# A change to a kernel

A Trainium2 kernel in raw Bass. Each change is traced through the code before it is run; then its result is given, and at the end why.

## The inputs

From the reference program:

~~~python
kernel_name = 'mk_gnn_ffn_d1_gnn_r8_ab3d14'
~~~

The reference program's inputs, by name, type and shape:

~~~text
x: float32 [12500, 256]
src: int32 [212500]
dst: int32 [212500]
L0_gnn_W: float32 [256, 256]
L0_gnn_att_src: float32 [4, 64]
L0_gnn_att_dst: float32 [4, 64]
L0_gnn_bias: float32 [256]
L0_gnn_ln_gamma: float32 [256]
L0_gnn_ln_beta: float32 [256]
L0_ffn_Wr: float32 [256, 8]
L0_ffn_br: float32 [8]
L0_ffn_W1: float32 [8, 256, 512]
L0_ffn_b1: float32 [8, 512]
L0_ffn_W2: float32 [8, 512, 256]
L0_ffn_b2: float32 [8, 256]
L0_ffn_gamma: float32 [256]
L0_ffn_beta: float32 [256]
~~~

## The kernel

This version passes the check below. Parts that the changes do not touch are left out, as marked.

~~~python
from contextlib import ExitStack
import math
import concourse.bass as bass
from concourse import mybir
F32 = mybir.dt.float32
BF16 = mybir.dt.bfloat16
I16 = mybir.dt.int16
I32 = mybir.dt.int32
U32 = mybir.dt.uint32
ALU = mybir.AluOpType
ACT = mybir.ActivationFunctionType
X = mybir.AxisListType.X
P = 128
TILES = 14
EARLY = 10
ACT_TILES = 4
# ... lines 17 to 24 left out
RING = 4
# ... lines 26 to 32 left out
GROUP = 512
# ... lines 34 to 43 left out
class At:
    def __init__(self, k, mul, off):
        self.k, self.mul, self.off = k, mul, off
    def number(self, lead=0):
        return self.k * self.mul + (self.off + lead)
    def slot(self, lead=0, ring=None):
        return (self.off + lead) % (ring or self.mul)
    def landed(self, dmas, lead=0, ring=None):
        ring = ring or self.mul
        return self.k * (16 * dmas * (self.mul // ring)) + 16 * dmas * ((self.off + lead) // ring + 1)
class Ticks:
    def __init__(self, sem, names, back):
        self.sem, self.names, self.back, self.at = sem, names.split(), back, 0
# ... lines 57 to 61 left out
    def value(self, name, at, lead=0):
        n = len(self.names)
        return at.k * (n * at.mul) + ((at.off + lead + self.back) * n + self.names.index(name) + 1)
    def wait(self, eng, name, at, lead=0):
        eng.wait_ge(self.sem, self.value(name, at, lead))
# ... lines 67 to 74 left out
        self.at = self.names.index(ahead[0]) if ahead else 0
# ... lines 76 to 82 left out
        self.at = n if then else 0
def build(nc, x, src_t, dst, W, att_src, att_dst, g_bias, g_gamma, g_beta, Wr, br, W1, b1, W2, b2,
          f_gamma, f_beta, out, N, E):
    D = x.shape[1]
    H, C = att_src.shape
    NE, _, F = W1.shape
    KD, KF = D // P, F // P
    chunks, STEPS, BLOCKS, GROUPS = sizes(N, E)
# ... lines 91 to 93 left out
    TW = AD + H
# ... lines 95 to 104 left out
    QB = GROUP // P
# ... lines 106 to 114 left out
    with ExitStack() as ctx:
        def sb(name, shape, dt=F32):
            return ctx.enter_context(nc.sbuf_tensor(name, shape, dt))
        def sem(name):
            return ctx.enter_context(nc.semaphore(name))
        bank = [ctx.enter_context(nc.psum_tensor(f"bank{i}", [P, 512], F32)) for i in range(8)]
# ... lines 121 to 129 left out
        ones = sb("ones", [P, P])
# ... lines 131 to 209 left out
        wr_sb = sb("wr_sb", [P, KD, NE])
        rt = sb("rt", [1, 16, NE])
        top_i = sb("top_i", [1, NE], U32)
        top_ii = sb("top_ii", [1, NE], I32)
        wtop = sb("wtop", [P, 2])
        b1_sb = sb("b1_sb", [P, 2, KF])
        b2_sb = sb("b2_sb", [P, 2, D])
        b2_w = sb("b2_w", [P, D])
        fst = sb("fst", [P, QB, 6])
        fmv = sb("fmv", [P, QB, 2])
        ft = sb("ft", [P, QB])
        fv = sb("fv", [P, QB])
        fh = sb("fh", [P, QB])
        fq = sb("fq", [P, QB])
        flat_msg = msg[:, :, :, :].rearrange("p a t c -> p (a t c)")
        flat_rows = rows[:, :, :, :].rearrange("p a t c -> p (a t c)")
        flat_oh = oh[:, :, :, :].rearrange("p a t n -> p (a t n)")
        def part(flat, at, *shape):
            names = "abcd"[:len(shape)]
            assert at + math.prod(shape) <= flat.shape[1]
            return flat[:, at:at + math.prod(shape)].rearrange(
                f"p ({' '.join(names)}) -> p {' '.join(names)}", **dict(zip(names, shape)))
        n_in, n_row, n_xT = PAIR_RING * 2 * D, PAIR_RING * 2 * TW, 4 * KD * P
        x_in = part(flat_msg, 0, PAIR_RING, 2, D)
        row_out = part(flat_msg, n_in, PAIR_RING, 2, TW)
        xT = part(flat_msg, n_in + n_row, 2, 2, KD, P)
        w_att = part(flat_msg, n_in + n_row + n_xT, KD, 2, D)
        hT = part(flat_msg, 0, 2 * KF, GROUP)
        fxn = part(flat_msg, 2 * TILES * HC1 - 3 * QB * D, 3, QB, D)
        assert 2 * TILES * HC1 - 3 * QB * D >= max(TILES * HC1, 2 * KF * GROUP)
        slot_size, n_w = TILES * TW, 2 * KD * F
        EP = chunks * TILES
        wide = flat_rows[:, 0:EP].bitcast(I32)
        x_idx = flat_oh[:, 0:chunks * TILES].bitcast(I32)
        assert 2 * EP <= GATHERS * TW
        x_parts = [slice(i, min(i + X_BATCH, chunks)) for i in range(0, chunks, X_BATCH)]
        x_ring = X_SLOT * (RING - 1) // X_BATCH
        slot_parts = X_SLOT // X_BATCH
# ... lines 248 to 262 stand in the diff
        s_x = [sem(f"s_x{i}") for i in range(PAIR_RING)]
        s_tab = [sem(f"s_tab{i}") for i in range(PAIR_RING)]
        s_pad = sem("s_pad")
        s_sched = sem("s_sched")
        s_wide = sem("s_wide")
        s_narrow = sem("s_narrow")
# ... lines 269 to 272 left out
        s_win = [sem(f"s_win{i}") for i in range(RING)]
        s_xidx = sem("s_xidx")
        s_xrow = [sem(f"s_xrow{i}") for i in range(x_ring)]
        s_xsrc = [sem(f"s_xsrc{i}") for i in range(x_ring)]
        s_xrest = sem("s_xrest")
        s_xe = [sem(f"s_xe{i}") for i in range(2)]
# ... lines 279 to 285 stand in the diff
        s_stored = sem("s_stored")
        s_const = sem("s_const")
        s_pool = sem("s_pool")
        s_setup = sem("s_setup")
        s_once = sem("s_once")
        s_exp = sem("s_exp")
# ... lines 292 to 294 left out
        s_sp_held = sem("s_sp_held")
# ... lines 296 to 299 left out
        MSGS = [f"msg{i}" for i in range((TILES - ACT_TILES) // 2)]
        dve2 = Ticks(sem("dve2"), """
# ... lines 302 to 306 left out
        act2 = Ticks(sem("act2"), """oh_b* we we_act carry msgs0 ln2 y2 asrc^ msgs rexp acc carried nT oh* xrow xT wself selfm ln1 y1 xln xrstd""", 6)
        pe2 = Ticks(sem("pe2"), "nodemax* agg lT^ nT xrow xT lastT^ turned^ expand* carry half", 6)
        fin = At(0, 1, 0)
# ... lines 310 to 312 left out
        HID = [f"h{i}" for i in range(2 * KF)]
        def each(name, n=4):
            return " ".join(f"{name}_{i}" for i in range(n))
# ... lines 316 to 323 left out
        psX = [bank[i][:, :].rearrange("p (b k n) -> p b k n", b=2, k=KD) for i in (0, 1)]
        psH = [bank[i][:, 0:D + 2 * H] for i in (2, 3, 6, 7)]
        psW = bank[4][:, 0:D + 2 * H]
        psS = bank[5]
        psT, psR, psM = bank[0][0:SR, 0:P], bank[0][:, P:P + SR], bank[0][:, P + SR:P + 4 * SR]
        psO = [bank[i][:, :].bitcast(BF16)[:, 0:TILES // 2 * P] for i in (1, 2)]
        psE = bank[3][:, 0:3 * 2 * H * TILES]
        psA = bank[4][:, 0:HC1]
        psC = bank[5][0:1, 0:AW]
        psXT = [bank[5][:, 320:320 + P], bank[6][:, 328:328 + P]]
        psXR = bank[6][:, 64:64 + D + H]
        psV = bank[6][:, 0:TILES * H].rearrange("p (t h) -> p t h", h=H)
        psN = bank[7][:, 0:KD * (P + 1)].rearrange("p (k n) -> p k n", k=KD)
        psU = [bank[i][:, :] for i in range(PF)]
        psAl, psGa = [u[:, 0:HG] for u in psU], [u[:, HG:] for u in psU]
        psBe = [bank[i][:, :].rearrange("p (m n) -> p m n", m=2) for i in (4, 5)]
        psY = [bank[i][:, :].rearrange("p (q d) -> p q d", d=D) for i in (6, 7)]
        N_ATT = 3
        N_WX = N_ATT + 1
        N_LOWS = N_WX + 10
        N_DIAG = N_LOWS + 1 + 2 * 9 + 4
# ... lines 345 to 354 stand in the diff
        block = ctx.enter_context(nc.Block())
        def row(v):
            return v.rearrange("(a d) -> a d", a=1)
        def head_cols(ap):
            return ap.rearrange("p (h c) -> p h c", h=H)
        def over(ap, n):
            return ap.unsqueeze(len(ap.shape)).to_broadcast([*ap.shape, n])
        def hold(eng, counted, at=None):
            if at is None or not isinstance(at.k, int):
                eng.sem_inc(counted, 1)
        def four(k, step):
            for j in range(RING):
                step(At(k, RING, j + 1), -2, 5)
        def far_rounds(eng, total, step, long=False, left=0):
            end = left * RING + 3
            with eng.If(total > SURE * RING + 3):
                with eng.Fori(SURE - left, (STEPS - 3) // RING - left, WALK) as far:
                    with eng.If(far * RING + end < total):
                        with nc.Fori(far, far + WALK, engines=[eng.engine], hint_back_edge=long) as k:
# ... lines 374 to 376 left out
        def walk(eng, total, step, long=False, **final):
            early = eng.value_load(tot_i[0:1, 1:2], min_val=(SURE - 1) * RING + 3, max_val=STEPS - RING)
            for j in range(-4, 1):
                step(At(0, RING, j), -j, 5)
            for n in range(1, (SURE - 1) * RING + 1):
                step(At(0, RING, n), -2, 5)
            far_rounds(eng, total, step, long, left=1)
            for j in range(RING):
                step(At(early // RING, RING, j + 1), -2, 5, **(final if j == RING - 1 else {}))
        def among(lo, hi):
            return [lo <= lag <= hi for lag in (-2, -1, 0, 1, 2, 3, 4, 5)]
        def behind(total):
            return [At(total // RING, RING, j) for j in (1, 2, 3)]
        def each_pair(begin, end):
            return [At(p // PAIR_RING, PAIR_RING, p % PAIR_RING) for p in range(begin, end)]
        def pair_ahead(c):
            return (c - X_AHEAD) * PAIRS // chunks
        def stage(c):
            c = (c + x_turn * X_BATCH) % (x_ring * X_BATCH)
            return (c // X_SLOT + 1) * slot_size + c % X_SLOT * D
        def parts_of(slot):
            return [len(x_parts) - x_ring + (slot - 1) * slot_parts + j for j in range(slot_parts)]
        def x_rows_out(part):
            return (x_src.rearrange("(q i) d -> q (i d)", i=chunks)[:, part.start * D:part.stop * D],
                    flat_rows[:, bass.ds(stage(part.start), (part.stop - part.start) * D)])
# ... lines 402 to 411 left out
        def steps_to_run(eng):
            eng.wait_ge(s_setup, N_SETUP)
            return eng.value_load(tot_i[0:1, 0:1], min_val=SURE * RING + 3, max_val=STEPS)
        @block.sync
        def _(sp):
            sp.dma_start(wx[:, :, 0:D], W.rearrange("(k p) n -> p k n", p=P)).then_inc(s_w, 16)
            def load_pair(at, lead):
                sp.dma_start(x_in[:, at.slot(lead), :, :],
                             x[bass.ds(at.number(lead) * PAIR, PAIR), :].rearrange("(p b) d -> p b d", b=2))\
                  .then_inc(s_x[at.slot(lead)], 16)
            for b in range(3):
                load_pair(At(0, PAIR_RING, 0), b)
            sp.wait_ge(s_setup, 1)
# ... lines 425 to 427 left out
            for i, v in enumerate((g_bias, g_gamma, g_beta)):
                sp.dma_start(g_aff[:, i, :], row(v).to_broadcast([P, D])).then_inc(s_aff, 16)
            sp.dma_start(wr_sb[:, :, :], Wr.rearrange("(k p) e -> p k e", p=P)).then_inc(s_fwr, 16)
            sp.dma_start(rt[:, 0, :], row(br)).then_inc(s_fwr, 16)
            def store_pair(at, lead):
                p1_act.wait(sp, "lg1", at, lead)
                hold(sp, s_sp_held, at)
                sp.dma_start(table[bass.ds(at.number(lead) * PAIR, PAIR), :].rearrange("(p b) c -> p b c", b=2),
                             row_out[:, at.slot(lead), :, :]).then_inc(s_tab[at.slot(lead)], 16)
            def store_x(i):
                landed = sum(p.stop - p.start for p in x_parts[i % x_ring:i + 1:x_ring])
                sp.wait_ge(s_xrow[i % x_ring], 16 * landed)
                hold(sp, s_sp_held)
                sp.dma_start(*x_rows_out(x_parts[i])).then_inc(s_xsrc[i % x_ring], 16)
            def pair(at, more, stores=True):
                if more:
                    p1_pe.wait(sp, "T*", at, -2)
                    hold(sp, s_sp_held, at)
                    p1_dve.wait(sp, "stats*", at, -2)
                    hold(sp, s_sp_held, at)
# ... lines 448 to 464 left out
            def load_edges(at):
                slot = at.slot(1)
                c = entry(1, at, 5, chunks - 1)
                sp.dma_start(idx[slot][:, :], src_t[bass.ds(c * P, P), :]).then_inc(s_idx[slot], 16)
            def load_dst(slot, c):
                sp.dma_start(dst_s[:, slot, :], dst16.rearrange("(t o e) -> t o e", o=1, e=P)
                             [bass.ds(c * TILES, TILES), :, :].to_broadcast([TILES, R5, P])).then_inc(s_dst[slot], 16)
                sp.dma_start(dst_b[:, slot, :], dst16.rearrange("(a e) -> a e", e=CHUNK)
                             [bass.ds(c, 1), :].to_broadcast([P, CHUNK])).then_inc(s_dst[slot], 16)
            def load_window(at, lead):
                slot = at.slot(lead)
                w = entry(0, at, lead, N)
                sp.dma_start(tab_w[:, slot, :], table[bass.ds(w, P), :]).then_inc(s_win[slot], 16)
                sp.dma_start(x_w[:, slot, :], x[bass.ds(w, P), :]).then_inc(s_win[slot], 16)
            def store_xn(at, slot):
                w = entry(0, at, 0, N)
                sp.dma_start(xn_rows[bass.ds(w, P), :], xn[:, slot, :]).then_inc(s_xn, 16)
                sp.dma_start(xn_cols[:, :, bass.ds(w, P)].rearrange("k p n -> p k n"), xn_t[:, slot, :, :])\
                  .then_inc(s_xn, 16)
            def load_x(slot, c):
                sp.dma_start(xe[:, slot, :], x_src[bass.ds(c * P, P), :]).then_inc(s_xe[slot], 16)
            def step(at, lo, hi):
                before, prev, own, ahead, far, to_row, to_turn, to_load = among(lo, hi)
                if to_load:
                    dve2.wait(sp, "xstat", at, -1)
                    hold(sp, s_sp_held, at)
                    pe2.wait(sp, "xT", at, -1)
                    hold(sp, s_sp_held, at)
                    load_x(at.slot(5, 2), entry(1, at, 5, chunks - 1))
                if ahead:
                    sp.wait_ge(s_rows[at.slot(1)], rows_landed(at, 1))
                    hold(sp, s_sp_held, at)
                    load_edges(at)
                if far:
                    dve2.wait(sp, "ohT^", at)
                    hold(sp, s_sp_held, at)
                    load_dst(at.slot(0, 2), entry(1, at, 4, chunks - 1))
                if prev:
                    sp.wait_ge(s_mid, at.k * (16 * RING) + 16 * (at.off + 1))
                    hold(sp, s_sp_held, at)
                if prev:
                    dve2.wait(sp, "xmid", at)
                    hold(sp, s_sp_held, at)
                    w = entry(0, at, -1, N)
                    sp.dma_start(x_mid[bass.ds(w, P), :], x_o[:, at.slot(-1, 2), 0:D]).then_inc(s_mid, 16)
                    if ahead:
                        load_window(at, 3)
                if before:
                    sp.wait_ge(s_xn, at.k * (32 * RING) + 32 * (at.off + 1))
                    hold(sp, s_sp_held, at)
                    dve2.wait(sp, "xn", at)
                    hold(sp, s_sp_held, at)
                    act2.wait(sp, "nT", at)
                    hold(sp, s_sp_held, at)
                    store_xn(At(at.k, at.mul, at.off - 2), at.slot(0, 2))
# ... lines 520 to 527 left out
            hold(sp, s_sp_held)
# ... lines 529 to 531 left out
            for j in range(RING):
                pairs(IDX_AT[j], IDX_AT[j + 1])
                c = sp.value_load(step_tab[0:1, 1, TAB_LEAD + j:TAB_LEAD + j + 1], min_val=0, max_val=chunks - 1)
                sp.dma_start(idx[j][:, :], src_t[bass.ds(c * P, P), :]).then_inc(s_idx[j], 16)
# ... lines 536 to 539 left out
            for i, p in enumerate(x_parts):
# ... lines 541 to 543 left out
            hold(sp, s_sp_held)
            for j in range(2):
                load_dst(j, sp.value_load(step_tab[0:1, 1, TAB_LEAD + j:TAB_LEAD + j + 1], min_val=0, max_val=chunks - 1))
            x_left(sp, range(len(x_parts) - x_ring, len(x_parts)))
            load_x(0, sp.value_load(step_tab[0:1, 1, TAB_LEAD:TAB_LEAD + 1], min_val=0, max_val=chunks - 1))
# ... lines 549 to 551 left out
            def loop_step(at, lo, hi):
                step(at, lo, hi)
                if lo >= 1:
                    load_window(At(0, RING, 0), RING - lo)
                if lo == 1:
                    for i, v in enumerate((f_gamma, f_beta)):
# ... lines 558 to 561 left out
                    for r, n in col_pads:
                        sp.dma_start(xn_cols[:, :, r:r + n].rearrange("k p n -> p k n"),
                                     zeros[:, 0:n].unsqueeze(1).to_broadcast([P, KD, n])).then_inc(s_pad, 16)
                if lo == 0:
                    sp.wait_ge(s_pad, 16 * (2 * len(pads) + len(col_pads)))
                    hold(sp, s_sp_held, at)
            walk(sp, total, loop_step)
            ahead_of_last, last, over_last = behind(total)
            step(ahead_of_last, -2, 0)
            def load_rows(at, lead, to, rows_of):
                sp.dma_start(to[:, at.slot(lead), :, :],
                             rows_of[bass.ds(at.number(lead) * GROUP, GROUP), :].rearrange("(q p) d -> p q d", p=P))\
                  .then_inc(s_fx[at.slot(lead)], 16)
            def load_cols(at, lead):
                sp.dma_start(fxT[:, at.slot(lead), :, :],
                             xn_cols[:, :, bass.ds(at.number(lead) * GROUP, GROUP)].rearrange("k p n -> p k n"))\
                  .then_inc(s_fx[at.slot(lead)], 16)
            def load_group(at, lead):
                load_cols(at, lead)
                load_rows(at, lead, fxn, xn_rows)
                load_rows(at, lead, fx, x_mid)
            dve2.wait(sp, MSGS[-1], last, -2)
            hold(sp, s_sp_held)
            act2.wait(sp, "msgs", last, -2)
# ... lines 586 to 591 stand in the diff
            for g in range(2):
                load_cols(At(0, 3, 0), g)
                load_rows(At(0, 3, 0), g, fxn, xn_rows)
            step(over_last, -2, -1)
            fin_act.wait(sp, "nT", fin)
            hold(sp, s_sp_held)
            sp.wait_ge(s_xn, (total + 2) * 32)
            hold(sp, s_sp_held)
            store_xn(last, 0)
            for slot in range(RING):
                for sem_, n in ((s_idx, (total + (RING - 1 + RING - 1 - slot)) // RING * 16),
                                (s_win, (total + (1 + RING - 1 - slot)) // RING * 32)):
                    sp.wait_ge(sem_[slot], n)
                    hold(sp, s_sp_held)
            for slot in range(2):
                sp.wait_ge(s_dst[slot], (total + (1 + 2 - slot)) // 2 * 32)
                hold(sp, s_sp_held)
                sp.wait_ge(s_xe[slot], (total + (RING - slot)) // 2 * 16)
                hold(sp, s_sp_held)
# ... lines 611 to 620 stand in the diff
                sp.dma_start(w2_sb[:, i, :, :],
                             W2[bass.ds(e, 1), :, :].rearrange("o (k p) f -> p (o k) f", p=P)).then_inc(s_fw2, 16)
                sp.dma_start(b2_sb[:, i, :], b2[bass.ds(e, 1), :].to_broadcast([P, D])).then_inc(s_fw2, 16)
            sp.wait_ge(s_mid, (total + 2) * 16)
            hold(sp, s_sp_held)
            sp.wait_ge(s_xn, (total + 3) * 32)
            hold(sp, s_sp_held)
            sp3.credit(sp)
            with sp.Fori(0, (GROUPS - 1) // 6) as k:
                for j in range(6):
                    at3, at2 = At(k * 2, 3, j), At(k * 3, 2, j)
                    dve3.wait(sp, "out", at2, -1)
                    hold(sp, s_sp_held)
                    load_group(at3, 2)
                    dve3.wait(sp, "out", at2)
                    hold(sp, s_sp_held)
                    sp.dma_start(out[bass.ds(at2.number() * GROUP, GROUP), :].rearrange("(q p) d -> p q d", p=P),
                                 fo[:, at2.slot(), :, :]).then_inc(s_stored, 16)
                    sp.wait_ge(s_stored, at2.k * 32 + 16 * (j + 1))
                    hold(sp, s_sp_held)
                    sp3.skip(sp, ["stored"], at2)
            last = At(0, 2, GROUPS - 1)
            dve3.wait(sp, "out", last)
            hold(sp, s_sp_held)
            tail = [(r, min(P, N - r)) for r in range((GROUPS - 1) * GROUP, N, P)]
            for q, (r, n) in enumerate(tail):
                sp.dma_start(out[r:r + n, :], fo[0:n, last.slot(), q, :]).then_inc(s_stored, 16)
            sp.wait_ge(s_stored, 16 * (GROUPS - 1 + len(tail)))
            for j in range(3):
                sp.wait_ge(s_fx[j], 48 * len([g for g in range(GROUPS + 1) if g % 3 == j]))
        @block.gpsimd
        def _(pool):
            pool.iota(iota_col[:, :], [[0, 1]], base=0, channel_multiplier=1,
                      allow_small_or_imprecise_dtypes=True).then_inc(s_const, 1)
            pool.memset(ones[:, :], 1.0).then_inc(s_const, 1)
# ... lines 656 to 662 left out
            def gather_x(c):
# ... lines 664 to 669 left out
                pool.indirect_dma_start(flat_rows[:, bass.ds(stage(c), D)], None, x,
                                        bass.IndirectOffsetOnAxis(ap=x_idx[:, c * TILES + GATHERS:(c + 1) * TILES], axis=0),
# ... lines 672 to 682 left out
            def gather(at, lo, hi, repeated=False, cell=0, tiles=GATHERS):
# ... lines 684 to 691 left out
                if not first_row:
                    act2.wait(pool, "msgs", at, -3)
                    hold(pool, s_granted, at)
                    dve2.wait(pool, MSGS[-1], at, -3)
# ... lines 696 to 703 left out
                for t in range(GATHERS):
# ... lines 705 to 709 left out
                    if t < tiles:
                        n = LAST_ROWS if tiles < GATHERS and t == tiles - 1 else P
                        pool.indirect_dma_start(rows[0:n, slot, t, :], None, table,
                                                bass.IndirectOffsetOnAxis(ap=idx[slot][0:n, t:t + 1], axis=0),
                                                bounds_check=None, oob_is_err=False).then_inc(s_rows[slot], 16)
            for n in range(-4, SURE * RING + 1):
                gather(At(0, RING, n), -n if n < 1 else -2, 5)
# ... lines 717 to 720 left out
            pool.wait_ge(s_once, 4)
            for g in range(GROUPS - 1):
                at, at3 = At(0, 2, g), At(0, 3, g)
                b11, b21 = [fxT[:, at3.slot(), k, 0:HG] for k in range(KD)]
                b12, b22 = [fxT[:, at3.slot(), k, HG:] for k in range(KD)]
                pool.wait_ge(s_fx[at3.slot()], at3.landed(3))
# ... lines 727 to 734 left out
        def _(pe):
# ... lines 736 to 750 left out
            pe.wait_ge(s_setup, N_ATT)
            for k in range(KD):
                mm = pe.matmul(psW[:, D:], ones[:, :], wx[:, k, D:], start=(k == 0), stop=(k == KD - 1))
            mm.then_inc(s_once, 1)
            pe.wait_ge(s_setup, N_WX)
# ... lines 756 to 771 left out
            pe.wait_ge(s_setup, N_LOWS)
            pe.matmul(psS[:, 0:256], ones[0:1, :], lows[0:1, 1, :], start=True, stop=True)
            pe.matmul(psS[:, 256:512], ones[0:1, :], lows[0:1, 2, :], start=True, stop=True).then_inc(s_once, 1)
            pairs(SCHED_AT[0], SCHED_AT[1])
            pe.wait_ge(s_setup, N_DIAG)
# ... lines 777 to 780 left out
            mm.then_inc(s_once, 1)
# ... lines 782 to 789 left out
            def step(at, lo, hi, late=True, before_carry=0):
                s, q = at.slot(0, 2), at.slot(-1, 2)
                before, prev, own, ahead, far, to_row, to_turn, to_load = among(lo, hi)
                def sums(tiles, of, lead):
                    for t in tiles:
                        if t == TILES - ACT_TILES:
                            act2.wait(pe, "msgs0", at, lead)
                        elif t == TILES - ACT_TILES // 2:
                            act2.wait(pe, "msgs", at, lead)
                        elif t % 2 == 0 and t // 2 < len(MSGS):
                            dve2.wait(pe, MSGS[t // 2], at, lead)
                        mm = pe.matmul(psA, oh[:, of, t, :], msg[:, of, t, :], start=(t == 0), stop=(t == TILES - 1))
                    return mm
                if ahead:
                    dve2.wait(pe, "LAST_LO*", at)
# ... lines 805 to 824 left out
                if before:
                    dve2.wait(pe, "xn", at)
                    dve2.wait(pe, "zsum", at, -1)
# ... lines 828 to 833 left out
                if to_row:
                    dve2.wait(pe, MSGS[-1], at)
# ... lines 836 to 841 left out
                if to_turn:
                    pe.wait_ge(s_xe[at.slot(4, 2)], at.landed(1, 4, 2))
                    dve2.wait(pe, MSGS[-1], at)
# ... lines 845 to 851 left out
                if far:
                    dve2.wait(pe, "LASTMAX^", at)
                    pe2.mark("lastT^", pe.matmul(psR, lastmax[:, :], ident[0:SR, 0:SR], start=True, stop=True))
                    dve2.wait(pe, "ohT^", at)
# ... lines 856 to 862 left out
                if ahead:
                    dve2.wait(pe, "LO*", at)
# ... lines 865 to 873 left out
                if prev:
                    dve2.wait(pe, "merged3", at)
# ... lines 876 to 880 left out
                if own:
                    act2.wait(pe, "acc", at)
                    pe2.mark("half", sums(range(before_carry, EARLY), s, 0))
                else:
                    pe2.skip(pe, ["half"], at)
            walk(pe, total, step)
            ahead_of_last, last, over_last = behind(total)
            step(ahead_of_last, -2, 1)
# ... lines 889 to 895 stand in the diff
                    return w1_sb[:, e, k, (2 * h + i) * P:(2 * h + i + 1) * P]
                def combo(c, m):
                    e, h = divmod(m, KF // 2)
# ... lines 899 to 905 stand in the diff
                    if m % 2:
                        pe3.mark(f"P2_{m // 2}", mm)
                pool3.wait(pe, "T4", at)
                pe.wait_ge(s_setup, N_COMBOS)
                for m in range(PF):
                    act3.wait(pe, f"p1_{m}", at)
                    pe3.mark(f"P5_{m}", pe.matmul(psGa[m], combo(0, m), fx_c[:, 0, :], start=False, stop=True,
                                                  skip_group_check=True))
                for m in range(PF):
                    act3.wait(pe, f"p5_{m}", at)
                    pe3.mark(f"P6_{m}", pe.matmul(psAl[m], combo(1, m), fx_c[:, 1, :], start=False, stop=True,
                                                  skip_group_check=True))
                for m in range(PF):
                    act3.wait(pe, f"u2_{m}", at)
                    pe3.mark(f"P7_{m}", pe.matmul(psAl[m], combo(2, m), fx_c[:, 2, :], start=False, stop=True,
                                                  skip_group_check=True))
                for m in range(PF):
                    dve4.wait(pe, f"c22_{m}", at)
                    pe3.mark(f"P4_{m}", pe.matmul(psAl[m], block_of(1, 1, m), fx_c[:, 3, :], start=False, stop=True,
                                                  skip_group_check=True))
                for m in range(PF):
# ... lines 927 to 932 stand in the diff
                    for f in range(2 * KF):
                        e, fk = divmod(f, KF)
                        if q == QB // 2 and f % 2 == 0:
                            act3.wait(pe, f"c12_{f // 2}", at)
                        mm = pe.matmul(psY[q // 2][:, q % 2, :], hT[:, f, q * P:(q + 1) * P], w2_sb[:, e, fk, :],
                                       start=(f == 0), stop=(f == 2 * KF - 1))
                pe3.mark("out", mm)
            def last_group(at, at3):
                n = QL * P
                pe.wait_ge(s_fx[at3.slot()], at3.landed(3))
                for f in range(2 * KF):
                    e, fk = divmod(f, KF)
# ... lines 945 to 947 left out
                    for k in range(KD):
                        mm = pe.matmul(psU[f % len(psU)][:, 0:n], w1_sb[:, e, k, fk * P:(fk + 1) * P],
                                       fxT[:, at3.slot(), k, 0:n], start=(k == 0), stop=(k == KD - 1))
                    fin_pe3.mark(HID[f], mm)
                dve3.wait(pe, "res", at, -1)
                for q in range(QL):
                    for f in range(2 * KF):
                        e, fk = divmod(f, KF)
                        if q == 0:
                            fin_act3.wait(pe, HID[f], fin)
                        mm = pe.matmul(psY[q // 2][:, q % 2, :], hT[:, f, q * P:(q + 1) * P], w2_sb[:, e, fk, :],
                                       start=(f == 0), stop=(f == 2 * KF - 1))
                fin_pe3.mark("out", mm)
            fin_dve.wait(pe, "xn", fin)
            dve2.wait(pe, "zsum", over_last)
            for k in range(KD):
                mm = pe.matmul(psN[:, k, :], xn[:, 0, k * P:(k + 1) * P], turn_by[:, 2, :], start=True, stop=True)
            mm.then_inc(s_once, 1)
            pe.wait_ge(s_setup, N_MEAN)
            pe.wait_ge(s_fwr, 64)
# ... lines 968 to 977 stand in the diff
        @block.scalar
        def _(act):
            x_lists = src_t[0:chunks * P, :].rearrange("(q i) t -> q (i t)", i=chunks)
            act.dma_start(x_idx[:, 0:X_FIRST * TILES], x_lists[:, 0:X_FIRST * TILES]).then_inc(s_xidx, 16)
            for i, v in enumerate((att_src, att_dst)):
# ... lines 983 to 1010 left out
            pair_rstd(At(0, PAIR_RING, 0), 0)
# ... lines 1012 to 1017 left out
            def step(at, lo, hi, late=True, missing=0):
                s, q = at.slot(0, 2), at.slot(-1, 2)
                before, prev, own, ahead, far, to_row, to_turn, to_load = among(lo, hi)
                def copy_one_hots(to):
                    half = TILES // 2
                    for i in range(2):
                        ins = act.activation(to[:, i * half:(i + 1) * half, :],
# ... lines 1025 to 1040 left out
                if own:
                    dve2.wait(act, "DMIN", at)
# ... lines 1043 to 1056 left out
                if before:
                    dve2.wait(act, "mv_m", at)
# ... lines 1059 to 1075 left out
                if prev:
                    dve2.wait(act, "r_d", at)
                    act2.mark("rexp", act.activation(r_f[:, :], r_d[:, :], ACT.Exp))
                    pe2.wait(act, "agg", at)
                    dve2.wait(act, "biased3", at, -1)
# ... lines 1081 to 1116 left out
                if own:
                    dve2.wait(act, "self_d", at)
# ... lines 1119 to 1127 left out
                if prev:
                    dve2.wait(act, "mv", at)
# ... lines 1130 to 1134 left out
                if to_turn:
                    dve2.wait(act, "xvar", at)
# ... lines 1137 to 1142 left out
            ahead_of_last, last, over_last = behind(total)
# ... lines 1144 to 1150 left out
            act.wait_ge(s_setup, N_MEAN)
# ... lines 1152 to 1154 left out
            for n in N_EXP:
                act.wait_ge(s_setup, n)
                act.activation(rt[:, 13, :], rt[:, 14, :], ACT.Exp).then_inc(s_exp, 1)
            act3.credit(act)
            def group(at):
                def bias(i, m):
                    e, h = divmod(m, KF // 2)
                    return b1_sb[:, e, 2 * h + i:2 * h + i + 1]
                for m in range(PF):
                    pe3.wait(act, f"P1_{m}", at)
                    act3.mark(f"p1_{m}", act.activation(hT[:, 2 * m, 0:HG], psAl[m], ACT.Copy))
                for m in range(PF):
                    pe3.wait(act, f"P5_{m}", at)
                    act3.mark(f"p5_{m}", act.activation(hT[:, 2 * m + 1, HG:], psGa[m], ACT.Copy))
                for m in range(PF):
                    pe3.wait(act, f"P6_{m}", at)
                    act3.mark(f"u2_{m}", act.activation(hT[:, 2 * m, HG:], psAl[m], ACT.Copy))
                for m in range(PF):
                    if m % 2 == 0:
                        dve4.wait(act, f"c11_{m // 2}", at)
                    act3.mark(f"c11_{m}", act.activation(hT[:, 2 * m, 0:HG], hT[:, 2 * m, 0:HG], ACT.Gelu, bias=bias(0, m)))
                for m in range(PF):
                    pe3.wait(act, f"P4_{m}", at)
                    act3.mark(f"c21_{m}", act.activation(hT[:, 2 * m + 1, 0:HG], psAl[m], ACT.Gelu, bias=bias(1, m)))
                for m in range(PF):
                    dve4.wait(act, f"c22_{m}", at)
                    act3.mark(f"c22_{m}", act.activation(hT[:, 2 * m + 1, HG:], hT[:, 2 * m + 1, HG:], ACT.Gelu, bias=bias(1, m)))
                for m in range(PF):
                    dve4.wait(act, f"c12_{m}", at)
                    act3.mark(f"c12_{m}", act.activation(hT[:, 2 * m, HG:], hT[:, 2 * m, HG:], ACT.Gelu, bias=bias(0, m)))
# ... lines 1185 to 1196 left out
        def _(dve):
            done = [0]
            def link(ins):
                done[0] += 1
                ins.then_inc(s_setup, 1)
                dve.wait_ge(s_setup, done[0])
# ... lines 1203 to 1238 left out
            dve.wait_ge(s_once, 1)
# ... lines 1240 to 1266 left out
            dve.wait_ge(s_once, 2)
# ... lines 1268 to 1300 left out
            dve.wait_ge(s_once, 3)
# ... lines 1302 to 1313 left out
            def step(at, lo, hi):
# ... lines 1315 to 1322 left out
                def done(name):
                    if name not in left_out:
                        dve2.wait(dve, name, at)
# ... lines 1326 to 1362 left out
                pr, part = psR.rearrange("p (t r) -> p t r", r=R5), [last_p[:, :, i, :] for i in range(3)]
# ... lines 1364 to 1382 left out
                mark(own, "D", lambda: dve.tensor_tensor(le[:, :, :], ze[:, :, :], edge_v[:, :, H:], ALU.subtract))
# ... lines 1384 to 1530 left out
            ahead_of_last, last, over_last = behind(total)
# ... lines 1532 to 1560 left out
            def halves(at):
# ... lines 1562 to 1566 left out
                for m in range(PF):
                    pe3.wait(dve, f"P7_{m}", at)
                    dve4.mark(f"c22_{m}", dve.tensor_tensor(hT[:, 2 * m + 1, HG:], psAl[m], hT[:, 2 * m + 1, HG:], ALU.add))
                for m in range(PF):
                    pe3.wait(dve, f"P3_{m}", at)
                    dve4.mark(f"c12_{m}", dve.tensor_tensor(hT[:, 2 * m, HG:], psGa[m], hT[:, 2 * m, HG:], ALU.add))
            def summed(at, at3, n_q, out):
                y = fo[:, at.slot(), 0:n_q, :]
                out()
                sp3.wait(dve, "stored", at, -2)
                for i in range(0, n_q, 2):
                    n = min(2, n_q - i)
                    ins = dve.tensor_tensor(y[:, i:i + n, :], psY[i // 2][:, 0:n, :], fxn[:, at3.slot(), i:i + n, :], ALU.add)
                dve3.mark("res", ins)
            def finished(at, at3, n_q):
                y = fo[:, at.slot(), 0:n_q, :]
# ... lines 1583 to 1585 left out
                dve3.mark("b2", dve.tensor_tensor(y, y, b2_w[:, :].unsqueeze(1).to_broadcast([P, n_q, D]), ALU.add))
# ... lines 1587 to 1589 left out
                for q in range(n_q):
                    ins = dve.scalar_tensor_tensor(out=y[:, q, :], in0=y[:, q, :], scalar=fmv[:, q, 0:1],
                                                   in1=f_aff[:, 0, :], op0=ALU.subtract, op1=ALU.mult)
# ... lines 1593 to 1599 left out
                dve3.mark("out", dve.tensor_tensor(y, y, fx[:, at3.slot(), 0:n_q, :], ALU.add))
# ... lines 1601 to 1603 left out
            dve2.wait(dve, "xmid", over_last)
# ... lines 1605 to 1611 left out
            fin_dve.mark("xn", dve.tensor_scalar(xn[:, 0, :], x_o[:, 0, 0:D], x_o[:, 0, D:D + 1], ln2[:, 3:4],
                                                 ALU.subtract, ALU.mult))
            dve.wait_ge(s_once, 4)
            link(dve.tensor_tensor(zcol[:, :], zcol[:, :], psN[:, :, P], ALU.add))
            assert done[0] == N_MEAN
            dve.wait_ge(s_once, 5)
            link(dve.scalar_tensor_tensor(out=rt[:, 1, :], in0=bank[4][0:1, 0:NE], scalar=1.0 / N, in1=rt[:, 0, :],
                                          op0=ALU.mult, op1=ALU.add))
            exps = [0]
            def softmax(src, to):
                link(dve.tensor_reduce(rt[:, 15, 0:1], rt[:, src, :], X, ALU.max))
                link(dve.tensor_scalar(rt[:, 14, :], rt[:, src, :], rt[:, 15, 0:1], None, ALU.subtract))
                assert done[0] == N_EXP[exps[0]]
                exps[0] += 1
                dve.wait_ge(s_exp, exps[0])
                link(dve.tensor_reduce(rt[:, 15, 1:2], rt[:, 13, :], X, ALU.add))
                link(dve.reciprocal(rt[:, 15, 2:3], rt[:, 15, 1:2]))
                link(dve.tensor_scalar(rt[:, to, :], rt[:, 13, :], rt[:, 15, 2:3], None, ALU.mult))
            softmax(1, 2)
            capacity = float(math.ceil(N * CAPACITY_FACTOR / NE))
            link(dve.tensor_scalar(rt[:, 3, :], rt[:, 2, :], float(N), 1e-30, ALU.mult, ALU.max))
            link(dve.reciprocal(rt[:, 4, :], rt[:, 3, :]))
            link(dve.tensor_scalar(rt[:, 5, :], rt[:, 4, :], capacity, 1.0, ALU.mult, ALU.min))
            link(dve.tensor_tensor(rt[:, 6, :], rt[:, 5, :], rt[:, 2, :], ALU.mult))
            link(dve.max(rt[:, 8, :], rt[:, 6, :]))
# ... lines 1637 to 1642 stand in the diff
            assert done[0] == N_EXP[exps[0]]
            dve.wait_ge(s_exp, exps[0] + 1)
            link(dve.tensor_reduce(rt[:, 15, 1:2], rt[:, 13, 0:2], X, ALU.add))
            link(dve.reciprocal(rt[:, 15, 2:3], rt[:, 15, 1:2]))
# ... lines 1647 to 1663 stand in the diff
                link(dve.tensor_scalar(flat, flat, wtop[:, i:i + 1], None, ALU.mult))
            link(dve.tensor_scalar(b2_w[:, :], b2_sb[:, 0, :], wtop[:, 0:1], None, ALU.mult))
            link(dve.scalar_tensor_tensor(out=b2_w[:, :], in0=b2_sb[:, 1, :], scalar=wtop[:, 1:2], in1=b2_w[:, :],
                                          op0=ALU.mult, op1=ALU.add))
            assert done[0] == N_EXPERT
            def groups(g, n_q=QB):
                return At(0, 2, g), At(0, 3, g), n_q
            for g in range(GROUPS - 1):
                at = At(0, 2, g)
# ... lines 1673 to 1677 left out
            whole, short = groups(GROUPS - 2), groups(GROUPS - 1, QL)
# ... lines 1679 to 1682 left out
def kernel(**inputs):
# ... lines 1684 to 1686 left out
    N, E = inputs["x"].shape[0], inputs["src"].shape[0]
    chunks, _, blocks, _ = sizes(N, E)
# ... lines 1689 to 1711 left out
~~~

## The check

Each version is built for the chip and then run in the instruction-level simulator with its race detector on. The run must end, and the outputs must be finite and agree with the reference within bounds. A version can fail by a data race, a semaphore race, a deadlock, NaN or inf, wrong values, a read of memory that it has not written, or a refusal by the build. The simulator fills memory that was never written with NaN and refuses most reads of bytes that still belong to an earlier tile.

## Change 1, to the kernel above

~~~diff
--- before.py
+++ after.py
@@ -248,15 +248,17 @@
         x_turn = -len(x_parts) % x_ring
         narrow = flat_rows[:, EP:2 * EP].bitcast(I16)[:, 0:EP]
         fx = part(flat_rows, 0, 3, QB, D)
-        w1_sb = part(flat_rows, slot_size, 2, KD, F)
-        w2_sb = part(flat_rows, slot_size + n_w, 2, KF, D)
-        fo = part(flat_rows, slot_size + 2 * n_w, 2, QB, D)
-        fxT = part(flat_rows, 3 * slot_size, 3, KD, GROUP)
+        n_all = NE * KD * F
+        w1_all = part(flat_rows, 3 * QB * D, NE, KD, F)
+        fxT = part(flat_rows, RING * slot_size - 3 * KD * GROUP, 3, KD, GROUP)
+        w1_sb = sb("w1_sb", [P, 2, KD, F])
+        w2_sb = sb("w2_sb", [P, 2, KF, D])
+        fo = sb("fo", [P, 2, QB, D])
         HG, PF = GROUP // 2, KF
         assert KD == 2 and KF % 2 == 0 and PF == 4
         w1_c = part(flat_oh, 0, 4, 2, KF // 2, P)
         fx_c = part(flat_oh, 4 * KF * P, 4, HG)
-        assert 3 * QB * D <= slot_size and slot_size + 2 * n_w + 2 * QB * D <= 3 * slot_size
+        assert 3 * QB * D + n_all <= RING * slot_size - 3 * KD * GROUP
         s_w = sem("s_w")
         s_att = sem("s_att")
         s_aff = sem("s_aff")
@@ -279,7 +281,7 @@
         s_mid = sem("s_mid")
         s_xn = sem("s_xn")
         s_fwr = sem("s_fwr")
-        s_fw1 = [[sem(f"s_fw1_{i}_{half}") for half in range(2)] for i in range(2)]
+        s_fw1 = sem("s_fw1")
         s_fb1 = sem("s_fb1")
         s_fw2 = sem("s_fw2")
         s_fx = [sem(f"s_fx{i}") for i in range(3)]
@@ -345,10 +347,11 @@
         N_SETUP = N_DIAG + 2
         N_MEAN = N_SETUP + 2 + 1
         N_PICKED = N_MEAN + 13
-        N_EXP = [N_MEAN + 3, N_PICKED + 2, N_PICKED + 7]
+        N_CHOSEN = [N_PICKED + 1, N_PICKED + 2]
+        N_COMBOS = N_PICKED + 6
+        N_EXP = [N_MEAN + 3, N_COMBOS + 2, N_COMBOS + 7]
         N_TOP = N_EXP[2] + 3
-        N_COMBOS = N_TOP + 5
-        N_EXPERT = N_COMBOS + 4
+        N_EXPERT = N_TOP + 5
         WTOP = 9
         pads = [(r, min(P, XO_ROWS - r)) for r in range(N, XO_ROWS, P)]
         col_pads = [(r, min(D, XO_ROWS - r)) for r in range(N, XO_ROWS, D)]
@@ -586,6 +589,12 @@
             hold(sp, s_sp_held)
             for g in range(2):
                 load_rows(At(0, 3, 0), g, fx, x_mid)
+            dve2.wait(sp, MSGS[-1], last)
+            hold(sp, s_sp_held)
+            act2.wait(sp, "msgs", last)
+            hold(sp, s_sp_held)
+            sp.dma_start(w1_all.rearrange("p e k f -> p (e k) f"),
+                         W1.rearrange("e (k p) f -> p (e k) f", p=P)).then_inc(s_fw1, 16)
             step(last, -2, 0)
             pe2.wait(sp, "agg", last)
             hold(sp, s_sp_held)
@@ -611,10 +620,6 @@
             sp.wait_ge(s_setup, N_PICKED)
             picked = [sp.value_load(top_ii[0:1, i:i + 1], min_val=0, max_val=NE - 1) for i in range(2)]
             for i, e in enumerate(picked):
-                for half in range(2):
-                    f = slice(half * F // 2, (half + 1) * F // 2)
-                    sp.dma_start(w1_sb[:, i, :, f], W1[bass.ds(e, 1), :, f].rearrange("o (k p) f -> p (o k) f", p=P))\
-                      .then_inc(s_fw1[i][half], 16)
                 sp.dma_start(b1_sb[:, i, :], b1[bass.ds(e, 1), :].rearrange("o (k p) -> p (o k)", p=P),
                              allow_slow_non_contiguous=True).then_inc(s_fb1, 16)
             for i, e in enumerate(picked):
@@ -889,7 +894,7 @@
             step(last, -2, 0, before_carry=EARLY // 2)
             step(over_last, -2, -1, late=LAST_LATE)
             pe3.credit(pe)
-            def group(at, at3):
+            def group(at, at3, between=None):
                 x0, x1 = [fxT[:, at3.slot(), k, 0:HG] for k in range(KD)], [fxT[:, at3.slot(), k, HG:] for k in range(KD)]
                 def block_of(i, k, m):
                     e, h = divmod(m, KF // 2)
@@ -899,7 +904,7 @@
                     return w1_c[:, c, e, h, :]
                 pe.wait_ge(s_fx[at3.slot()], at3.landed(3))
                 for m in range(PF):
-                    pe.wait_ge(s_fw1[m // 2][m % 2], 16)
+                    pe.wait_ge(s_setup, N_CHOSEN[m // (PF // 2)])
                     pe3.mark(f"P1_{m}", pe.matmul(psAl[m], block_of(0, 0, m), x0[0], start=True, stop=True))
                 for m in range(PF):
                     mm = pe.matmul(psBe[m // 2][:, m % 2, :], block_of(0, 1, m), x0[1], start=True, stop=True)
@@ -927,6 +932,8 @@
                     act3.wait(pe, f"c21_{m}", at)
                     pe3.mark(f"P3_{m}", pe.matmul(psGa[m], combo(3, m), x1[1], start=False, stop=True,
                                                   skip_group_check=True))
+                if between:
+                    between()
                 dve3.wait(pe, "res", at, -1)
                 pe.wait_ge(s_setup, N_EXPERT)
                 for q in range(QB):
@@ -968,10 +975,12 @@
             for k in range(KD):
                 mm = pe.matmul(bank[4][0:1, 0:NE], zcol[:, k:k + 1], wr_sb[:, k, :], start=(k == 0), stop=(k == KD - 1))
             mm.then_inc(s_once, 1)
-            pe.wait_ge(s_setup, N_TOP)
-            pe.matmul(bank[5][:, 0:2], ones[0:1, :], rt[0:1, WTOP, 0:2], start=True, stop=True).then_inc(s_once, 1)
-            pe.wait_ge(s_setup, N_TOP + 1)
-            with pe.Fori(0, (GROUPS - 1) // 6) as k:
+            def weights_out():
+                pe.wait_ge(s_setup, N_TOP)
+                pe.matmul(psY[1][:, 0, 0:2], ones[0:1, :], rt[0:1, WTOP, 0:2], start=True, stop=True).then_inc(s_once, 1)
+            for j in range(6):
+                group(At(0, 2, j), At(0, 3, j), weights_out if j == 0 else None)
+            with pe.Fori(1, (GROUPS - 1) // 6) as k:
                 for j in range(6):
                     group(At(k * 3, 2, j), At(k * 2, 3, j))
             last_group(At(0, 2, GROUPS - 1), At(0, 3, GROUPS - 1))
@@ -1637,6 +1646,18 @@
             link(dve.max_index(top_i[:, :], rt[:, 8, :], rt[:, 6, :]))
             link(dve.tensor_copy(top_ii[:, :], top_i[:, :]))
             assert done[0] == N_PICKED
+            picked = [dve.value_load(top_ii[0:1, i:i + 1], min_val=0, max_val=NE - 1) for i in range(2)]
+            dve.wait_ge(s_fw1, 16)
+            for i, e in enumerate(picked):
+                link(dve.tensor_copy(w1_sb[:, i, :, :].unsqueeze(1), w1_all[:, bass.ds(e, 1), :, :]))
+                assert done[0] == N_CHOSEN[i]
+            a11, a12, a21, a22 = [w1_sb[:, :, k, :].rearrange("p e (h i f) -> p e h i f", i=2, f=P)[:, :, :, i, :]
+                                  for i in range(2) for k in range(KD)]
+            link(dve.tensor_tensor(w1_c[:, 0, :, :, :], a21, a22, ALU.add))
+            link(dve.tensor_tensor(w1_c[:, 1, :, :, :], w1_c[:, 0, :, :, :], a11, ALU.subtract))
+            link(dve.tensor_tensor(w1_c[:, 2, :, :, :], a11, a21, ALU.subtract))
+            link(dve.tensor_tensor(w1_c[:, 3, :, :, :], a12, w1_c[:, 1, :, :, :], ALU.subtract))
+            assert done[0] == N_COMBOS
             softmax(6, 7)
             link(dve.max(rt[:, 8, :], rt[:, 7, :]))
             link(dve.tensor_scalar(rt[:, 14, :], rt[:, 8, :], rt[:, 8, 0:1], None, ALU.subtract))
@@ -1647,17 +1668,7 @@
             link(dve.tensor_scalar(rt[:, WTOP, 0:2], rt[:, 13, 0:2], rt[:, 15, 2:3], None, ALU.mult))
             assert done[0] == N_TOP
             dve.wait_ge(s_once, 6)
-            link(dve.tensor_copy(wtop[:, :], bank[5][:, 0:2]))
-            for e in range(2):
-                for half in range(2):
-                    dve.wait_ge(s_fw1[e][half], 16)
-            a11, a12, a21, a22 = [w1_sb[:, :, k, :].rearrange("p e (h i f) -> p e h i f", i=2, f=P)[:, :, :, i, :]
-                                  for i in range(2) for k in range(KD)]
-            link(dve.tensor_tensor(w1_c[:, 0, :, :, :], a21, a22, ALU.add))
-            link(dve.tensor_tensor(w1_c[:, 1, :, :, :], w1_c[:, 0, :, :, :], a11, ALU.subtract))
-            link(dve.tensor_tensor(w1_c[:, 2, :, :, :], a11, a21, ALU.subtract))
-            link(dve.tensor_tensor(w1_c[:, 3, :, :, :], a12, w1_c[:, 1, :, :, :], ALU.subtract))
-            assert done[0] == N_COMBOS
+            link(dve.tensor_copy(wtop[:, :], psY[1][:, 0, 0:2]))
             dve.wait_ge(s_fw2, 64)
             for i in range(2):
                 flat = w2_sb[:, i, :, :].rearrange("p k d -> p (k d)")
~~~

### Trace

1. The diff in order.
 - Buffers: `w1_all` is a new view of `flat_rows` at 3*QB*D. `fxT` moves to the tail of the ring. `w1_sb`, `w2_sb` and `fo` become their own SBUF tensors.
 - Semaphores: four `s_fw1` semaphores become one.
 - Constants: `N_CHOSEN` is new, `N_COMBOS` moves ahead of the second softmax, and `N_EXP`, `N_TOP` and `N_EXPERT` are renumbered.
 - SP: one load of all `W1` before `step(last, -2, 0)`; the per-expert `w1_sb` loads go.
 - PE: `group` gains `between`. P1 waits on `N_CHOSEN`. The broadcast of the top weights moves into `weights_out`, called inside group 0, and its target goes from bank 5 to `psY[1]`. Six groups are unrolled and `Fori` starts at 1.
 - DVE: `value_load` of the picks, two dynamic copies and the four combos come before `softmax(6, 7)`. `wtop` is read from `psY[1]`.

2. Layout. KD = 2 and PF = KF = 4, so F = 512. QB = 512/128 = 4 and D = 256. `fx` takes 3*4*256 = 3072 elements. `w1_all` starts at 3072 and takes NE*1024. `fxT` takes 3*2*512 = 3072 at the end of the ring. The new assert keeps `w1_all` below `fxT`. The old assert gave slot_size >= 3072, so `fxT` stays inside slot 3, where it was before. The three new tensors take 2*2*512*4 = 8 KiB, 2*4*256*4 = 8 KiB and 2*2*4*256... = 4096 B per slot, 16 KiB for two if QB*D were 2048.

3. Correction to the `fo` figure: QB*D = 1024, two slots are 2048 fp32, which is 8 KiB. Growth is 24 KiB per partition. HC1, AD and many tensors are in lines left out, so the total cannot be formed.

4. Load of all `W1`. The destination is [P, NE*KD, F]. In the source the e step is KD times the k step, so `(e k)` merges. Could it overwrite rows still being read? `total` has the form 4m+3 if `behind(total)` is to give total-2, total-1 and total. Then `last` is 4m+2, slot 2. The added waits are `dve2.wait(sp, MSGS[-1], last)` and `act2.wait(sp, "msgs", last)`. The printed `sums` has PE read `oh` and `msg`, not `rows`. The load of `fx` into slot 0 rests on the same two names two steps back. Slot 3 held step 4m-1, older still. The two engines' in-order marks cover the older slots too.

5. Can those SP waits block the engines they wait for? SP has finished `step(ahead_of_last, -2, 0)`. What SP does later in `step(last)` is `store x_mid` and `store_xn`, which themselves wait for `xmid`, `xn` and `nT` of `last`. Both staging buffers have two slots (`at.slot(-1, 2)`, `at.slot(0, 2)`), so a producer in step `last` needs stores of earlier steps. The DVE lines that wait are left out; the printed lines show no cycle here.

6. Counting `s_setup`. After N_PICKED come two copies (+1, +2, matching `N_CHOSEN`) and four combos (+6 = `N_COMBOS`). `softmax(6, 7)` links twice before its exp: `N_COMBOS + 2`. Three more links reach +5, `max` +6, subtract +7 = `N_EXP[2]`. Reduce, reciprocal and scale reach +10 = `N_TOP`. Then `wtop`, two `w2_sb` scales and two `b2_w` links give +5 = `N_EXPERT`. All agree.

7. The dynamic copies. `top_ii` is written through `link`, which waits for the completion on DVE before `value_load`. `dve.wait_ge(s_fw1, 16)` is the full count of the one load, as the Trainium skill asks for a DMA. Source and destination are [P, 1, KD, F] fp32 in SBUF. P1_0 and P1_1 read expert 0 after `N_CHOSEN[0]`; P1_2 and P1_3 read expert 1 after `N_CHOSEN[1]`, and P2 comes after all four. No unwritten weight is read.

8. PSUM for early group 0. P1 writes banks 0 to 3, `psBe` banks 4 and 5. Logits in bank 4 are read by DVE at the link after `s_once` 5, far below `N_CHOSEN[0]`. Bank 7, used by `psY[1]`, held `psN`; DVE reads it up to N_MEAN, and ACT's final `nT` precedes its exps on its own queue. `weights_out` waits for `N_TOP`, which needs all three exps. Then `pe.wait_ge(s_setup, N_EXPERT)` stands before the output matmuls overwrite bank 7. The bank choice is ordered.

9. Who raises `s_once` to 6, and when? The PE increments printed are: psW, the psS pair, the diagonal block, psN, the router logits, making 5 at that point. The sixth is the `.then_inc(s_once, 1)` in `weights_out`. DVE holds at `dve.wait_ge(s_once, 6)` just after `N_TOP`, before `wtop`.

10. PE in group 0, by hand.
 - P1_0..3: pass after `N_CHOSEN`.
 - P2, then `pool3.wait(pe, "T4", at)`: Pool needs `s_once` 4 and `s_fx`, both available. `N_COMBOS` is reached by DVE without PE.
 - P5 waits for `p1_m`. ACT comes to it after three exps, the last needing `N_EXP[2]` = `N_COMBOS + 7`, which DVE reaches before its wait for 6.
 - P6 waits for `p5_m`; P7 waits for `u2_m`. ACT supplies both in turn.
 - P4_0 waits: `dve4.wait(pe, f"c22_{m}", at)`.
 - P3 waits for ACT's `c21_m`.
 - Only after P3 stands `if between: between()`.

11. Can DVE supply `c22_0` while held at `s_once` 6? It is marked by `dve4.mark(f"c22_{m}", dve.tensor_tensor(...))` inside `halves`, on the same DVE queue. That instruction needs P7 of the group. The printed DVE text from the picks to `assert done[0] == N_EXPERT` is continuous once the hunks are joined and contains no call of `halves`. A call for group 0 earlier than that would wait for P7, which needs `N_CHOSEN` from DVE itself. So group 0's `halves` can only come after `N_EXPERT`, thus behind `dve.wait_ge(s_once, 6)`. Could an initial credit satisfy the wait? `value` for group 0 is `back * n + index + 1`, above the `back * n` of earlier rounds, so a mark of group 0 is required.

12. The cycle: PE stops at P4_0 for `c22_0`. DVE stops at `s_once >= 6`. The sixth increment is behind P4 and P3 on PE. ACT also stops: its `c11` activation in group 0 waits for `dve4` `c11_0`, from the same `halves`. In the old code the broadcast stood before the first group, so DVE got its sixth increment with no group work in between.

13. Remaining places. `Fori(1, (GROUPS - 1) // 6)` gives `At(k * 3, 2, j)` with k = 1 at number 6, following unrolled 0..5. The SP loop still starts at 0 and uses its own waits. `last_group` reads the same `w1_sb` views. None of this matters once step 12 holds.

14. Weighing. The ring overlay, counts and banks close. A refusal for space from the 24 KiB growth is possible but cannot be formed. The PE and DVE wait cycle does not depend on timing and is met in the first group on every schedule. The forecast is a hang in group 0, with PE at P4_0 and DVE at its wait for `s_once` 6.

Verdict before the run: it deadlocks (chance of passing: 3 in 100).

### Result

The version deadlocked.

~~~text
DeadlockException: Deadlock detected!
simulate(): machine quiescent with 47 timeline(s) still parked — deadlock:
  core 0 I-16354: parked on SemWait { wait: SyncWait { sync_type: semaphore, id: 188, ant_name: Some("pe3"), wait_mode: sem_ge_imm, wait_value: Some(76), wait_reg: None }, receive_overhead_ns: 35 }
  core 0 I-29346: parked on SemWait { wait: SyncWait { sync_type: semaphore, id: 189, ant_name: Some("dve4"), wait_mode: sem_ge_imm, wait_value: Some(23), wait_reg: None }, receive_overhead_ns: 29 }
[cut]
~~~

## Trying a fix

Steps 10 to 12 found this fault. The cut message names no engine; its wait for `dve4` 23 is likely PE's for `c22_0`, since the name lists are left out, and `pe3` 76 a dependent wait. The sixth `s_once` increment must precede P4, where DVE's reply is first needed.

~~~diff
--- before.py
+++ after.py
@@ -925,4 +925,6 @@
                     pe3.mark(f"P7_{m}", pe.matmul(psAl[m], combo(2, m), fx_c[:, 2, :], start=False, stop=True,
                                                   skip_group_check=True))
+                if between:
+                    between()
                 for m in range(PF):
                     dve4.wait(pe, f"c22_{m}", at)
@@ -933,6 +935,4 @@
                     pe3.mark(f"P3_{m}", pe.matmul(psGa[m], combo(3, m), x1[1], start=False, stop=True,
                                                   skip_group_check=True))
-                if between:
-                    between()
                 dve3.wait(pe, "res", at, -1)
                 pe.wait_ge(s_setup, N_EXPERT)
~~~

Before P4, PE needs only `N_TOP`, which DVE reaches with the three exps that ACT issues ahead of its groups. DVE then gets `s_once` 6, reaches `N_EXPERT` and can run `halves`. Bank 7 is idle until the output matmuls, which still wait for `N_EXPERT`, and no count changes. The remaining risk is a race that the hang hid, in the `flat_rows` overlay or the early group 0, whose guards are partly left out. Chance of passing: 84 in 100.

The patched version passed the check.

The pass confirms that raising `s_once` to 6 before P4 ends the wait cycle, and no race showed; the patched version was not run on a chip. It cures the fault and keeps the whole change. The forecast's "PE needs only `N_TOP`" is false: `pool3.wait(pe, "T4", at)` and the `act3` waits through `u2_m` also stand ahead. The reading of `dve4` 23 was a guess at left-out name lists. Calling `weights_out` ahead of group 0 is another place.

## Why change 1 failed

The deciding rule comes from the code: a handshake's increment has to be reachable before its engine waits for anything that the receiver does only after the handshake. The old code met it by raising `s_once` to 6 before the first group. A chip would hang too (not run): the Trainium skill's page on debugging hangs names unsatisfiable semaphore waits as a cause.

The trace in hindsight. Steps 10 to 12 decided it, and they hold. The counts hold when redone: `N_TOP` is `N_COMBOS` + 10, `N_EXPERT` five more, and five `s_once` increments precede `weights_out`. Step 12 places the mark of `c11_0` in the left-out start of `halves`, and step 4 rests on printed `sums` alone while other readers of `rows` may be left out. Step 2's 16 KiB for two slots of `fo` is wrong for this kernel, where QB*D is 1024; step 3 corrects the size to 8 KiB. The pass settles the space doubt of steps 3 and 14 for the build: the 24 KiB growth stands in the patched version and was accepted. It also shows no race in the `w1_all` overlay of step 4 in the simulator, and no block from the SP order of step 5, since the patched version keeps the two waits and the load ahead of `step(last, -2, 0)`. The trace named no second fault, and the run showed none.

To carry over. When a one-time handshake is moved inside a pipelined group, list every wait ahead of its increment on that engine, and check that none needs, directly or through another engine, a mark the receiving engine makes only after the handshake.
